# A change to a kernel

A Trainium2 kernel in raw Bass. Each change is traced through the code before it is run; then its result is given, and at the end why.

## The inputs

The reference program's inputs, by name, type and shape:

~~~text
x: float32 [64, 128, 512]
ctx_2048: float32 [64, 128, 512]
mask_BxS2_bk0: bool [64, 128]
L0_ffn_G: float32 [512, 8]
L0_ffn_gate_w: float32 [8, 64, 512]
L0_ffn_up_w: float32 [8, 64, 512]
L0_ffn_down_w: float32 [8, 512, 64]
L0_ffn_lora_A: float32 [8, 16, 512]
L0_ffn_lora_B: float32 [8, 512, 16]
~~~

## The kernel

This version passes the check below. Parts that the changes do not touch are left out, as marked.

~~~python
from contextlib import ExitStack
import numpy as np
import concourse.bass as bass
from concourse import mybir
F32 = mybir.dt.float32
F32R = mybir.dt.float32r
BF16 = mybir.dt.bfloat16
I32 = mybir.dt.int32
U32 = mybir.dt.uint32
U8 = mybir.dt.uint8
ALU = mybir.AluOpType
ACT = mybir.ActivationFunctionType
AX = mybir.AxisListType
B, S, D = 64, 128, 512
P = 128
KD = D // P
E, FE, R = 8, 64, 16
# ... lines 18 to 21 left out
TB = 4
NB = B // TB
# ... lines 24 to 29 left out
XW, SHIFT, RSTD, W1, ROW1, W2, ROW2, TOKEN = 520, 512, 513, 514, 515, 516, 517, 518
ZW = D + XW
NQ = TOK // P + EP - 1
GU = 2 * FE + R
WE = KD * GU
Q = FE // 2
KG = 3 * Q
assert 2 * R == Q
BA = 10
# ... lines 39 to 44 left out
EARLY_GROUPS = -(-KA // GB)
assert COVER <= NQ
GP = 32
SEG = 3 * E
SWEEP = B + 2
# ... lines 50 to 60 stand in the diff
CW = CT + KD * (S + E)
RO, RS = 9, 12
RI = RO + RS
IDENT, BEFORE, BASE, ROW0, LAST0, IOTA, NEXT, PART, SIGN, LOW, IDS, STRIPS, PACK = np.cumsum(
    [0, P, P, 2 * E, 2 * E, 2 * E, E, SEG, 1, 1, 1, TB, 2 * E]).tolist()
NCONST = PACK + len(GROUPS)
def xattn_moe(nc, x, cc, mask, wg, dn, dn_rest, g, consts, out):
    with ExitStack() as stack:
        def sb_of(held, name, shape, dt=F32):
            return held.enter_context(nc.sbuf_tensor(name, [P] + shape, dt))
        def sb(name, shape, dt=F32):
            return sb_of(stack, name, shape, dt)
        def sem(name):
            return stack.enter_context(nc.semaphore(name))
# ... lines 75 to 77 left out
        rd_ps = [stack.enter_context(nc.psum_tensor(f"rd{i}", [P, 1024], F32)) for i in range(2)]
        RD, RG = 256, 768
        xT_ps, sc_ps, pT_ps, rt_ps = bank0, bank1, bank2, bank3
        GMEAN, TABLES, OVER, PROD, STRIP = 128, (64, 256), 448, 0, 128
        hT_ps, gu_ps = (bank0, bank1), (bank2, rd_ps[0][:, 512:1024])
        gT_ps, y_ps = rd_ps[0][:, 0:512], (rd_ps[1][:, 0:512], rd_ps[1][:, 512:1024])
        wg_sb = sb("wg_sb", [E, WE])
        dn_a, dn_b = sb("dn_a", [E, WE], F32R), sb("dn_b", [E, WE], F32R)
        wg_flat, a_flat, b_flat = (w[:].rearrange("p e f -> p (e f)") for w in (wg_sb, dn_a, dn_b))
        g_sb, g_mean = sb("g_sb", [KD, E]), sb("g_mean", [E])
        g_strip, g_parts = sb("g_strip", [KD, GP]), sb("g_parts", [S])
        const_sb = sb("const_sb", [NCONST])
# ... lines 90 to 96 stand in the diff
        hT = sb("hT", [2, KD, P])
        avg = hT[:, 0, 0, :]
        th, gg = sb("th", [2, FE]), sb("gg", [2, KG])
        ggT_a, ggT_b = sb("ggT_a", [2, P], F32R), sb("ggT_b", [2, P], F32R)
        Z = 16
        counts, filled, n_blocks = sb("counts", [2, E], I32), sb("filled", [2, E], I32), sb("n_blocks", [2, E], I32)
        left_i, total127, filled128 = sb("left_i", [2, E], I32), sb("total127", [2, E]), sb("filled128", [2, E])
# ... lines 104 to 110 left out
        with ExitStack() as sweep:
# ... lines 112 to 114 left out
            mask_sb, any_sb = sb_of(sweep, "mask_sb", [S], U8), sb_of(sweep, "any_sb", [1])
            bias, valid = sb_of(sweep, "bias", [S + E], BF16), sb_of(sweep, "valid", [B])
# ... lines 117 to 132 left out
        def rows_of(q):
            slot = q % RI
            return z_own[:, slot, :] if slot < RO else z_shared[:, slot - RO, :]
        x1_rows = nc.dram_tensor("x1_rows", (ROWS, XW), F32).ap()
        z_rows = nc.dram_tensor("z_rows", (ROWS, ZW), F32).ap()
        x_loaded = [sem(f"x_loaded{i}") for i in range(RX)]
        cc_loaded = [sem(f"cc_loaded{i}") for i in range(RC)]
# ... lines 140 to 146 stand in the diff
        any_ready, valid_done, valid_ready, bias_ready = map(sem, ("any_ready", "valid_done", "valid_ready", "bias_ready"))
        masked_ready, prob_ready, rinv_ready = map(sem, ("masked_ready", "prob_ready", "rinv_ready"))
        pT_done, pT_ready, readout_done, x1_ready = map(sem, ("pT_done", "pT_ready", "readout_done", "x1_ready"))
        avg_set, mean_done, mean_ready, g_centred = map(sem, ("avg_set", "mean_done", "mean_ready", "g_centred"))
        strips_done, strips_ready, prod_done, prod_ready, part_ready = map(
            sem, ("strips_done", "strips_ready", "prod_done", "prod_ready", "part_ready"))
        after_set, dn_hi_set = sem("after_set"), sem("dn_hi_set")
        top_ready, which_ready, pair_ready, gap_step, turn_step, lexp_ready, hot_ready = map(
            sem, ("top_ready", "which_ready", "pair_ready", "gap_step", "turn_step", "lexp_ready", "hot_ready"))
        lsum_ready, linv_ready, count_done, place_ready, row_ready, token_ready, weight_ready = map(
            sem, ("lsum_ready", "linv_ready", "count_done", "place_ready", "row_ready", "token_ready", "weight_ready"))
        x1_scattered = [sem(f"x1_scattered{i}") for i in range(RE // TB)]
        total_done, tab_set, tab_step, table_ready, tabT_done, tabT_ready = map(
            sem, ("total_done", "tab_set", "tab_step", "table_ready", "tabT_done", "tabT_ready"))
        over_step, lanes_done, skip_ready = sem("over_step"), sem("lanes_done"), sem("skip_ready")
# ... lines 162 to 170 stand in the diff
        def down_rows(i):
            return slice(0, P) if i % 2 == 0 else slice(KG, P)
        def left(q, ring):
            return 16 * (q // ring)
# ... lines 175 to 181 left out
        def in_sweep(t, stage):
            return 0 <= t - stage < B
# ... lines 184 to 191 left out
        def _(sp):
            def load_x(n):
                if n >= RX:
                    sp.wait_ge(x1_ready, n - RX + 1)
                sp.dma_start(x_sb[:, n % RX, 0:D], x[n]).then_inc(x_loaded[n % RX], 16)
# ... lines 197 to 272 left out
        def _(pe):
            def turn_x(n):
                pe.wait_ge(xn_ready, n + 1)
                if n >= 1:
                    pe.wait_ge(xnT_ready, n)
                for k in range(KD):
                    mm = pe.transpose(xT_ps[:, k * P:(k + 1) * P], xn[:, n % 2, k * P:(k + 1) * P], ident)
                mm.then_inc(xT_done, 1)
# ... lines 281 to 283 left out
            def scores(n):
                pe.wait_ge(xnT_ready, n + 1)
                pe.wait_ge(cc_loaded[n % RC], 16 * (n // RC + 1))
                if n >= 1:
                    pe.wait_ge(masked_ready, n)
                    pe.wait_ge(part_ready, n)
                else:
                    pe.wait_ge(bias_ready, 2)
                    pe.wait_ge(before_ready, 1)
                pe.matmul(sc_ps[:, 0:S + E], tile_of[:, n:n + 1].broadcast_to([P, S]), bias[:], start=True, stop=False)
                for k in range(KD):
                    if k == KD // 2 and n >= 1:
                        turn_prob(n - 1)
                    mm = pe.matmul(sc_ps[:, 0:S + E], xnT[:, n % 2, k, :], by_feature(n, k, S + E), start=False, stop=(k == KD - 1))
                mm.then_inc(scores_done, 1)
            def strips_by_g(i):
                for n in (2 * i, 2 * i + 1):
                    pe.wait_ge(cc_loaded[n % RC], 16 * (n // RC + 1))
                if i == 0:
                    pe.wait_ge(g_centred, 2)
                else:
                    pe.wait_ge(x1_ready, 2 * i - 1)
                for k in range(0, KD, 2):
                    for j in range(4):
                        mm = pe.matmul(rd_ps[0][j * GP:(j + 1) * GP, STRIP:STRIP + S], g_strip[:, k + j % 2, :], by_feature(2 * i + j // 2, k + j % 2, S),
                                       start=(k == 0), stop=(k == KD - 2))
                mm.then_inc(strips_done, 1)
            def context_by_g(i):
                pe.wait_ge(strips_ready, i + 1)
                pe.matmul(rd_ps[0][:, PROD:PROD + 2 * E], g_parts[:], const_sb[:, STRIPS:STRIPS + 2 * E], start=True, stop=True).then_inc(prod_done, 1)
            def mean_g():
                pe.wait_ge(avg_set, 1)
                pe.wait_ge(g_loaded, 16)
                for k in range(KD):
                    mm = pe.matmul(pT_ps[:, GMEAN:GMEAN + E], avg, g_sb[:, k, :], start=(k == 0), stop=(k == KD - 1))
                mm.then_inc(mean_done, 1)
            def turn_prob(n):
                pe.wait_ge(prob_ready, n + 1)
                if n >= 1:
                    pe.wait_ge(pT_ready, n)
                pe.transpose(pT_ps[:, 0:S], prob[:, n % 2, :], ident).then_inc(pT_done, 1)
            def readout(n):
                pe.wait_ge(pT_ready, n + 1)
                pe.wait_ge(prod_ready, n // 2 + 1)
                if n >= 2:
                    pe.wait_ge(x1_ready, n - 1)
                pe.matmul(rd_ps[n % 2][:, RD:512], pT[:, n % 2, :], cc_sb[:, n % RC, 0:512 - RD], start=True, stop=True)
                pe.matmul(rd_ps[n % 2][:, 512:RG + E], pT[:, n % 2, :], cc_sb[:, n % RC, 512 - RD:CT], start=True, stop=True).then_inc(readout_done, 1)
            def add_rest(m):
                pe.wait_ge(place_ready, m + 1)
# ... lines 334 to 340 left out
            def rank(m):
                counted, chosen = rt_ps[:, 0:TB * 2 * E], hot[:, m % 2, :, :].rearrange("p b f -> p (b f)")
                pe.wait_ge(hot_ready, m + 1)
                if m == 0:
                    pe.wait_ge(before_ready, 3)
# ... lines 346 to 356 left out
            def total(m):
                add_rest(m - 1).then_inc(total_done, 1)
            def turn_table(i):
                (lo, hi), (first, last) = blocks_of(i), groups_of(i)
                pe.wait_ge(table_ready, 2 * i + 2)
                for k in range(4):
                    what = const_sb[:, PACK + first:PACK + last] if k < 2 else ident[:, lo:hi]
                    at = TABLES[i] + (k * (last - first) if k < 2 else 2 * (last - first) + (k - 2) * (hi - lo))
                    mm = pe.matmul(rt_ps[:, at:at + what.shape[1]], table[:, k:k + 1].broadcast_to([P, P]), what, start=False, stop=True, skip_group_check=True)
                mm.then_inc(tabT_done, 1)
# ... lines 367 to 400 stand in the diff
                else:
                    pe.wait_ge(row_loaded[q % RI], 16 * (q // RI + 1))
                if q >= 2:
                    pe.wait_ge(hT_ready, q - 1)
                for k in range(KD):
                    mm = pe.transpose(hT_ps[q % 2][:, k * P:(k + 1) * P], rows_of(q)[:, k * P:(k + 1) * P], ident)
                mm.then_inc(hT_done, 1)
            word = {}
            def expert_at(q):
                k, at = divmod(q, NQ)
                g = next(i for i, group in enumerate(GROUPS) if at in group)
                if q == 0:
                    pe.wait_ge(tabT_ready, 1)
                if q == KA:
                    pe.wait_ge(tabT_ready, 2)
# ... lines 416 to 421 stand in the diff
                    pe.wait_ge(gg_ready, q - 1)
                for k in range(KD):
                    mm = pe.matmul(gu_ps[q % 2][:, 0:GU], hT[:, q % 2, k, :], wg_flat[:, bass.ds(at + k * GU, GU)], start=(k == 0), stop=(k == KD - 1))
                mm.then_inc(gu_done, 1)
            def turn_gated(q):
                pe.wait_ge(gg_ready, q + 1)
                if q >= 1:
                    pe.wait_ge(lo_ready, q)
                pe.transpose(gT_ps[0:KG, 0:P], gg[:, q % 2, :], ident).then_inc(ggT_done, 1)
# ... lines 431 to 455 stand in the diff
                if gated is not None:
                    turn_gated(gated)
                if back is not None:
                    down(back, experts.pop(back))
                if t == RANKED:
                    rank(NB - 1)
                if t == SHARED:
# ... lines 463 to 465 left out
                if t == SKIP:
                    pe.wait_ge(over_step, 9)
                    pe.wait_ge(tabT_ready, 2)
                    pe.matmul(rt_ps[:, OVER:OVER + 2 * (COVER - KA)], ones[:], lanes[:].rearrange("p k q -> p (k q)"), start=False, stop=True, skip_group_check=True).then_inc(lanes_done, 1)
        @block.scalar
        def _(act):
            def keep_xT(n):
# ... lines 473 to 475 left out
                act.copy(xnT[:, n % 2, :, :], xT_ps[:].rearrange("p (k s) -> p k s", k=KD)).then_inc(xnT_ready, 1)
            def keep_pT(n):
# ... lines 478 to 480 left out
                act.activation(pT[:, n % 2, :], pT_ps[:, 0:S], ACT.Copy, scale=valid[:, n:n + 1]).then_inc(pT_ready, 1)
            def keep_strips(i):
# ... lines 483 to 485 left out
                act.copy(g_parts[:], rd_ps[0][:, STRIP:STRIP + S]).then_inc(strips_ready, 1)
            def keep_prod(i):
                slot = 2 * i % RC
                act.wait_ge(prod_done, i + 1)
                act.copy(cc_sb[:, slot:slot + 2, CG:CT], rd_ps[0][:, PROD:PROD + 2 * E].rearrange("p (n e) -> p n e", n=2)).then_inc(prod_ready, 1)
            def normalise_x(n):
# ... lines 492 to 498 left out
                act.activation(xn[:, n % 2, :], x_sb[:, n % RX, 0:D], ACT.Identity, scale=norm[:, m % 2, 0, b, 1:2],
                               bias=norm[:, m % 2, 0, b, 0:1]).then_inc(xn_ready, 1)
            def down_hi(i):
                act.wait_ge(dn_loaded, 16 * (i + 1))
                if i >= 2:
                    act.wait_ge(dn_ready, i - 1)
# ... lines 505 to 507 left out
                act.activation(dn_hi[own, i % 2, :].bitcast(F32R), dn_part(i)[own, :].bitcast(F32), ACT.Copy, scale=const_sb[own, SIGN:SIGN + 1]).then_inc(dn_hi_ready, 1)
            def down_same(i):
                act.wait_ge(dn_ready, i)
                act.copy(dn_part(i)[0:KG, :], dn_part(i - 1)[0:KG, :].bitcast(F32)).then_inc(dn_low_left, 1)
            def down_left(i):
                act.wait_ge(dn_hi_ready, i + 1)
                act.activation(dn_part(i).bitcast(F32), dn_part(i).bitcast(F32), ACT.Copy, scale=const_sb[:, LOW:LOW + 1]).then_inc(dn_low_left, 1)
            def softmax_exp(n):
# ... lines 516 to 519 left out
                act.activation(prob[:, n % 2, :], masked[:, n % 2, :], ACT.Exp, scale=-1.0, bias=rowmin[:, n % 2, :],
                               accum_out=rowsum[:, n % 2, :]).then_inc(prob_ready, 1)
            def keep_part(n):
                m, b = divmod(n, TB)
                act.wait_ge(scores_done, n + 1)
                act.activation(x_sb[:, n % RX, D:D + E], sc_ps[:, S:S + E], ACT.Copy, scale=std1[:, m % 2, b:b + 1]).then_inc(part_ready, 1)
            def router_exp(m):
# ... lines 527 to 532 stand in the diff
            act.wait_ge(const_loaded, 16)
            act.copy(tile_of[:], ident[:, 0:B]).then_inc(before_ready, 1)
            act.copy(before[:], const_sb[:, BEFORE:BEFORE + P]).then_inc(before_ready, 1)
            act.copy(base[:], const_sb[:, BASE:BASE + 2 * E]).then_inc(before_ready, 1)
            normalise_x(0)
            act.wait_ge(valid_done, 1)
            act.copy(valid[:], rt_ps[:, 0:B]).then_inc(valid_ready, 1)
            act.wait_ge(valid_ready, 1)
# ... lines 541 to 546 stand in the diff
                    keep_part(t - 1)
                if in_sweep(t, 2) and t % 2 == 0:
                    keep_prod((t - 2) // 2)
                if t + 2 in SUMS_AT:
                    down_hi(SUMS_AT.index(t + 2))
                if t in SUMS_AT:
                    i = SUMS_AT.index(t)
                    if i % 2 == 0:
                        down_left(i)
                    else:
                        down_same(i)
                if in_sweep(t, 0):
# ... lines 559 to 578 stand in the diff
                    act.wait_ge(t1_ready, q - 1)
                act.activation(th[:, q % 2, :], gu_ps[q % 2][:, 0:FE], ACT.Tanh, scale=0.5).then_inc(th_ready, 1)
            def gated_hi(q):
                act.wait_ge(ggT_done, q + 1)
# ... lines 583 to 595 stand in the diff
                if later is not None and later < NQ:
                    normalise(later)
                if t == SHARED - 1:
                    router_exp(NB - 1)
        @block.vector
        def _(dve):
            def early_stats(n):
# ... lines 603 to 605 left out
                dve.bn_stats(st1[:, n % 2, :], x_sb[:, n % RX, 0:D]).then_inc(st1_done, 1)
# ... lines 607 to 609 left out
            def stats_x(n):
# ... lines 611 to 614 left out
                dve.bn_stats(stats[:, (m - 1) % 2, 0, b, :], x_sb[:, n % RX, 0:D]).then_inc(x_stats, 1)
            def kinds(j):
                return slice(0 if j + 1 < NB else 1, 2)
            def moment_sums(j):
                of = stats[:, j % 2, kinds(j), :, :]
                if j + 1 < NB:
                    dve.wait_ge(x_stats, TB * j)
                dve.wait_ge(x1_stats, TB * j)
                if j == 1:
                    dve.wait_ge(early_step, 5 * len(early))
                else:
                    dve.wait_ge(norm_step, 3 * (j - 1))
                    dve.wait_ge(x_norm_ready, 2 * min(j - 1, NB - 2))
                dve.tensor_tensor(apart[:, kinds(j), :], of[:, :, :, 1], of[:, :, :, 4], ALU.subtract).then_inc(moment, 1)
                dve.tensor_tensor(means[:, kinds(j), :], of[:, :, :, 1], of[:, :, :, 4], ALU.add).then_inc(moment, 1)
                dve.tensor_tensor(sums[:, kinds(j), :], of[:, :, :, 2], of[:, :, :, 5], ALU.add).then_inc(moment, 1)
            def moment_square(j):
                dve.wait_ge(moment, MOMENTS * (j - 1) + 1)
                dve.scalar_tensor_tensor(out=apart[:, kinds(j), :], in0=apart[:, kinds(j), :], scalar=D / 4.0, in1=apart[:, kinds(j), :],
                                         op0=ALU.mult, op1=ALU.mult).then_inc(moment, 1)
            def moment_add(j):
                dve.wait_ge(moment, MOMENTS * (j - 1) + 4)
                dve.tensor_tensor(sums[:, kinds(j), :], sums[:, kinds(j), :], apart[:, kinds(j), :], ALU.add).then_inc(moment, 1)
            def moment_var(j):
                dve.wait_ge(moment, MOMENTS * (j - 1) + 5)
                dve.tensor_scalar(var[:, kinds(j), :], sums[:, kinds(j), :], 1.0 / D, EPS, ALU.mult, ALU.add).then_inc(moment, 1)
# ... lines 641 to 676 left out
            def stats_x1(n):
                m, b = divmod(n, TB)
                dve.wait_ge(x1_ready, n + 1)
                if m >= 2 and b == 0:
                    dve.wait_ge(moment, MOMENTS * (m - 1))
                dve.bn_stats(stats[:, (m + 1) % 2, 1, b, :], xe[:, n % RE, 0:D]).then_inc(x1_stats, 1)
# ... lines 683 to 691 left out
            def which_best(n):
                m, b = divmod(n, TB)
                dve.wait_ge(top_ready, n + 1)
                if m >= 2 and b == 0:
                    dve.wait_ge(pair_ready, m - 1)
                dve.max_index(which[:, m % 2, b, :], top[:, m % 2, b, :], xe[:, n % RE, D:D + E]).then_inc(which_ready, 1)
            def choose_pair(m):
                first, second = which[:, m % 2, :, 0], which[:, m % 2, :, 1]
                dve.wait_ge(which_ready, TB * m + TB)
                if m >= 1:
                    dve.wait_ge(turn_step, 2 * m)
                    dve.wait_ge(hot_ready, m)
                dve.tensor_tensor(pair[:, :, 0], first, second, ALU.min)
                dve.tensor_tensor(pair[:, :, 1], first, second, ALU.max)
                dve.tensor_tensor(turned[:], first, second, ALU.is_gt).then_inc(pair_ready, 1)
            def choose_hot(m):
                dve.wait_ge(pair_ready, m + 1)
                if m >= 2:
                    dve.wait_ge(count_done, m)
                dve.tensor_tensor(hot[:, m % 2, :, :].rearrange("p b (k e) -> p b k e", k=2),
                                  pair[:].rearrange("p b (k o) -> p b k o", o=1).broadcast_to([P, TB, 2, E]),
                                  const_sb[:, IOTA:IOTA + E].rearrange("p (b k e) -> p b k e", b=1, k=1).broadcast_to([P, TB, 2, E]),
                                  ALU.is_equal).then_inc(hot_ready, 1)
# ... lines 715 to 755 left out
            def early_scan():
                dve.wait_ge(tab_step, 2)
                dve.tensor_scalar(scan[0][:, :, Z:Z + E], filled[:], 1.0, None, ALU.mult).then_inc(tab_step, 1)
                dve.tensor_scalar(filled128[:], filled[:], -float(P), None, ALU.mult).then_inc(tab_step, 1)
# ... lines 760 to 768 left out
            def late_count():
                dve.wait_ge(tab_step, 19)
                dve.tensor_scalar(n_left[:], n_blocks[:], 1.0, None, ALU.mult).then_inc(tab_step, 1)
# ... lines 772 to 782 left out
            def keep_skip():
                dve.wait_ge(lanes_done, 1)
                dve.tensor_scalar(skip[:].rearrange("p k q -> p (k q)"), rt_ps[:, OVER:OVER + 2 * (COVER - KA)], q_here, float(ROWS),
                                  ALU.is_gt, ALU.mult).then_inc(skip_ready, 1)
            def keep_table(i):
# ... lines 788 to 790 left out
                dve.tensor_copy(packed[KEPT:KEPT + 1, :, first:last], rt_ps[KEPT:KEPT + 1, TABLES[i]:at].rearrange("p (k g) -> p k g", k=2))
                dve.tensor_copy(first_row[KEPT:KEPT + 1, :, lo:hi],
                                rt_ps[KEPT:KEPT + 1, at:at + 2 * (hi - lo)].rearrange("p (k q) -> p k q", k=2)).then_inc(tabT_ready, 1)
            dve.memset(zeros[:], 0.0)
            dve.memset(g_strip[:, :, E:GP], 0.0).then_inc(g_centred, 1)
            dve.memset(scan[0][:], 0.0).then_inc(tab_set, 1)
# ... lines 797 to 802 stand in the diff
            early_mean(1)
            mask_rows()
            for n in (2, 3):
                early_stats(n)
                early_mean(n)
            for t in range(SWEEP):
# ... lines 809 to 863 left out
                if t == 1:
                    dve.wait_ge(tab_set, 4)
                    dve.wait_ge(const_loaded, 16)
                    dve.tensor_copy(starts[:, :, 0:E], per_pass(ROW0, E)).then_inc(tab_set, 1)
                if in_sweep(t, 2):
                    best(t - 2)
                if t % TB == 2 and t // TB + 1 in range(2, NB):
                    x_norm(t // TB + 1)
                if in_sweep(t, 8) and (t - 8) % TB == 0:
# ... lines 873 to 886 stand in the diff
                return rows.rearrange("p (i c) -> p i c", c=Q)
            def gated(q):
                j = q % 2
                dve.wait_ge(th_ready, q + 1)
                if q >= 2:
                    dve.wait_ge(gg_ready, q - 1)
                dve.scalar_tensor_tensor(out=halves(t1[:, j, :])[:, 0:3:2, :], in0=halves(th[:, j, :]), scalar=1.0, in1=halves(gu_ps[j][:, 0:FE]),
                                         op0=ALU.add, op1=ALU.mult).then_inc(t1_ready, 1)
                dve.wait_ge(t1_ready, q + 1)
                if q >= 2:
# ... lines 897 to 910 stand in the diff
                dve.wait_ge(y_done, q + 1)
                if KA <= at < COVER:
                    dve.wait_ge(skip_ready, 1)
                    place_at = row[:, to:to + 1].bitcast(I32)
# ... lines 915 to 924 stand in the diff
                    gated_again(part)
                if back is not None:
                    add_expert(back)
                if t == RANKED + 1:
                    locate_place(NB - 1)
                    locate_row(NB - 1)
# ... lines 931 to 951 left out
        def _(pool):
            def early_norms(i):
# ... lines 954 to 959 left out
                pool.tensor_scalar(neg[:, 0, b], mv[:, m, b, 0], -1.0, None, ALU.mult).then_inc(early_step, 1)
                pool.wait_ge(early_step, done + 2)
                pool.tensor_tensor(norm[:, m, 0, b, 1], var[:, 0, b], nhalf[:, 0, b], ALU.pow).then_inc(early_step, 1)
# ... lines 963 to 969 left out
            def norms(m):
# ... lines 971 to 975 left out
                pool.tensor_scalar(neg[:, 1, :], means[:, 1, :], -0.5, None, ALU.mult).then_inc(norm_step, 1)
                pool.tensor_tensor(xe[:, own, RSTD], var[:, 1, :], nhalf[:, 1, :], ALU.pow).then_inc(norm_step, 1)
                pool.wait_ge(norm_step, 3 * m + 2)
                pool.tensor_tensor(xe[:, own, SHIFT], neg[:, 1, :], xe[:, own, RSTD], ALU.mult).then_inc(norm_step, 1)
            def number(m):
                own = slice(TB * m % RE, TB * m % RE + TB)
                pool.tensor_scalar(xe[:, own, TOKEN].bitcast(I32), const_sb[:, IDS:IDS + TB], float(TB * P * m), None, ALU.add).then_inc(token_ready, 1)
            def gaps(m):
# ... lines 984 to 988 left out
                pool.tensor_tensor(lexp[:, :, 0:E], mine, mine[:, :, 0:1].broadcast_to([P, TB, E]), ALU.subtract).then_inc(gap_step, 1)
                pool.wait_ge(gap_step, 2 * m + 1)
                pool.tensor_tensor(lexp[:, :, 0:E], lexp[:, :, 0:E], xe[:, own, RSTD:RSTD + 1].broadcast_to([P, TB, E]), ALU.mult).then_inc(gap_step, 1)
            def rows_at(row, at):
                return bass.IndirectOffsetOnAxis(ap=row[:, at:at + 1].bitcast(I32), axis=0)
            def turn_gaps(m):
                pool.wait_ge(gap_step, 2 * m + 2)
                pool.wait_ge(pair_ready, m + 1)
                pool.tensor_tensor(lexp[:, :, E], lexp[:, :, 1], turned[:], ALU.mult).then_inc(turn_step, 1)
                pool.wait_ge(turn_step, 2 * m + 1)
                pool.tensor_tensor(lexp[:, :, E + 1], lexp[:, :, 1], lexp[:, :, E], ALU.subtract).then_inc(turn_step, 1)
            def scatter_x1(n):
                m, row = n // TB, xe[:, n % RE, :]
                pool.wait_ge(row_ready, m + 1)
                pool.wait_ge(norm_step, 3 * m + 3)
                pool.wait_ge(token_ready, m + 1)
                pool.wait_ge(weight_ready, m + 1)
                pool.indirect_dma_start(out=x1_rows[:, :], out_offset=rows_at(row, ROW1), in_=row, in_offset=None,
                                        bounds_check=ROWS - 1, oob_is_err=False).then_inc(x1_scattered[m % (RE // TB)], 16)
            def down_parts(i):
# ... lines 1009 to 1014 stand in the diff
                if q < NQ:
                    pool.indirect_dma_start(out=z_rows[:, :], out_offset=rows_at(row, D + ROW2), in_=row, in_offset=None,
                                            bounds_check=ROWS - 1, oob_is_err=False).then_inc(row_left[q % RI], 16)
                else:
                    pool.indirect_dma_start(out=out[:, :], out_offset=rows_at(row, D + TOKEN), in_=row[:, D:2 * D], in_offset=None,
                                            bounds_check=TOK - 1, oob_is_err=False).then_inc(row_left[q % RI], 16)
# ... lines 1021 to 1027 left out
            def early_past():
                pool.wait_ge(tab_step, 7)
                pool.tensor_scalar(past[:, :, 0:E], scan[1][:, :, Z:Z + E], q_here, None, ALU.is_le).then_inc(tab_step, 1)
                pool.tensor_scalar(row_at[:, :, 0:E + 1], scan[1][:, :, Z - 1:Z + E], q_here, -float(P), ALU.subtract, ALU.mult).then_inc(tab_step, 1)
            def early_rows():
                pool.wait_ge(tab_step, 9)
                pool.tensor_tensor(row_at[:, :, 0:E + 1], row_at[:, :, 0:E + 1], starts[:, :, 0:E + 1], ALU.add).then_inc(tab_step, 1)
                pool.tensor_tensor(picked[:, :, 0:E], past[:, :, 0:E], const_sb[:, NEXT:NEXT + E].rearrange("p (k e) -> p k e", k=1).broadcast_to([P, 2, E]),
                                   ALU.mult).then_inc(tab_step, 1)
            def early_jump():
# ... lines 1038 to 1040 left out
                pool.tensor_tensor(jump[:, :, 0:E], jump[:, :, 0:E], past[:, :, 0:E], ALU.mult).then_inc(tab_step, 1)
            def early_table():
                pool.wait_ge(tab_step, 15)
                pool.tensor_tensor(jumps[:], jumps[:], row_at[:, :, 0], ALU.add).then_inc(tab_step, 1)
                pool.tensor_scalar(table[:, 0:2], expert[:], 1.0, None, ALU.mult).then_inc(table_ready, 1)
                pool.wait_ge(tab_step, 16)
                pool.tensor_scalar(table[:, 2:4], jumps[:], float(NOWHERE), None, ALU.min).then_inc(table_ready, 1)
            def late_one():
                pool.wait_ge(tab_step, 20)
                pool.tensor_scalar(scan[0][:, :, one], filled128[:], -1.0 / P, None, ALU.mult).then_inc(tab_step, 1)
# ... lines 1051 to 1069 left out
            def late_past():
                pool.wait_ge(tab_step, 33)
                pool.tensor_scalar(past[:], scan[1][:, :, Z:Z + SEG], q_here, None, ALU.is_le).then_inc(tab_step, 1)
                pool.tensor_scalar(row_at[:], scan[1][:, :, Z - 1:Z + SEG], q_here, -float(P), ALU.subtract, ALU.mult).then_inc(tab_step, 1)
            def late_rows():
                pool.wait_ge(tab_step, 35)
                pool.tensor_tensor(row_at[:], row_at[:], starts[:], ALU.add).then_inc(tab_step, 1)
                pool.tensor_tensor(picked[:], past[:], const_sb[:, NEXT:NEXT + SEG].rearrange("p (k e) -> p k e", k=1).broadcast_to([P, 2, SEG]),
                                   ALU.mult).then_inc(tab_step, 1)
            def late_jump():
# ... lines 1080 to 1082 left out
                pool.tensor_tensor(jump[:], jump[:], past[:], ALU.mult).then_inc(tab_step, 1)
            def late_table():
                pool.wait_ge(tab_step, 41)
                pool.tensor_tensor(jumps[:], jumps[:], row_at[:, :, 0], ALU.add).then_inc(tab_step, 1)
                pool.tensor_scalar(table[:, 0:2], expert[:], 1.0, None, ALU.mult).then_inc(table_ready, 1)
# ... lines 1088 to 1092 left out
            def overlap_jump():
# ... lines 1094 to 1096 left out
                pool.tensor_tensor(jump[:], jump[:], past[:], ALU.mult).then_inc(over_step, 1)
# ... lines 1098 to 1102 left out
                pool.tensor_scalar(over[:], over[:], 0.0, float(P), ALU.max, ALU.min).then_inc(over_step, 1)
            def overlap_lanes():
                pool.wait_ge(over_step, 7)
                for k in range(2):
# ... lines 1107 to 1115 stand in the diff
            pool.wait_ge(pad_set, 1)
            pool.wait_ge(const_loaded, 16)
            pool.tensor_scalar(after[:], const_sb[:, BEFORE:BEFORE + P], -1.0, 1.0, ALU.mult, ALU.add).then_inc(after_set, 1)
            pool.tensor_scalar(pad[:, D + ROW2:D + TOKEN + 1].bitcast(I32), const_sb[:, PART:PART + 1].broadcast_to([P, 2]), float(ROWS), None, ALU.add).then_inc(pad_set, 1)
            for t in range(SWEEP):
                if in_sweep(t, 10):
                    pool.wait_ge(x1_ready, min(t - 2, B))
                    scatter_x1(t - 10)
                if in_sweep(t, 9) and (t - 9) % TB == 0:
                    number((t - 9) // TB)
                if t % TB == 2 and t // TB + 1 in range(2, NB):
                    x_scale(t // TB + 1)
                if in_sweep(t, 6) and (t - 6) % TB == 0:
                    norms((t - 6) // TB)
# ... lines 1130 to 1137 stand in the diff
                if t == TALLY + 3:
                    early_step_of(1)
                if t == TALLY + 4:
                    early_step_of(2)
                    early_past()
                if t == TALLY + 5:
                    early_rows()
# ... lines 1145 to 1160 stand in the diff
                if q == COUNTED + 2:
                    late_others()
                if q == COUNTED + 3:
                    late_starts()
                if q == COUNTED + 4:
# ... lines 1166 to 1189 left out
def kernel(x, ctx_2048, mask_BxS2_bk0, L0_ffn_G, L0_ffn_gate_w, L0_ffn_up_w, L0_ffn_down_w, L0_ffn_lora_A, L0_ffn_lora_B):
# ... lines 1191 to 1199 left out
    into = np.concatenate([gate, up[:, :Q], lora_a, up[:, Q:]], 1)
    into = into.transpose(2, 0, 1).reshape(KD, P, E, GU).transpose(1, 2, 0, 3).reshape(P, E, KD * GU)
# ... lines 1202 to 1229 left out
~~~

## The check

Each version is built for the chip and then run in the instruction-level simulator with its race detector on. The run must end, and the outputs must be finite and agree with the reference within bounds. A version can fail by a data race, a semaphore race, a deadlock, NaN or inf, wrong values, a read of memory that it has not written, or a refusal by the build. The simulator fills memory that was never written with NaN and refuses most reads of bytes that still belong to an earlier tile. The race detector takes semaphore waits and drains, with what follows from them, as order. Queue order serves between TensorE's matmuls and transposes, except in the row-tile case below; on another engine it does not order a compute instruction's write after an earlier compute instruction's read, whatever the distance. It also counts as data races, when nothing orders them, two engines on one PSUM bank and 32-partition quadrant, reads included; two matmuls from different row tiles of one tiling mode into one bank and quadrant; and two Pool instructions in which different Q7 cores both read or both write the same 16 partitions, the cores being counted from each operand's start partition. A wait on an engine's compute instruction covers its earlier compute instructions. Most reads of SBUF or PSUM bytes last written under another tensor's name are refused, padding included.

## Change 1, to the kernel above

~~~diff
--- before.py
+++ after.py
@@ -50,11 +50,14 @@
 WARM = 44, 12
 SUMS_AT = sorted([*range(TB * 2 + 3, B, TB), TB * 4, TB * 5])
 assert len(SUMS_AT) == 2 * E
+ADDED_AT = [t + 1 for t in SUMS_AT]
+ROWS_AT = [2, 5, 18, 22]
+RESTS_AT = [2, 3, 4, 5, 6, 7, 18, 22, 23]
 PADDED_AT = [6, 7, 8, 8, 9, 9, 10, 11]
 assert len(PADDED_AT) == E
 TICKS = 2 * NQ + 3
 TALLY, EARLY_TABLE = TB * BA + 4, TB * BA + 14
-RANKED, SHARED, COUNTED, SUMMED, TABLE, OVERLAP, SKIP = 1, 5, 7, 21, 25, 26, 30
+RANKED, SHARED, COUNTED, SUMMED, TABLE, OVERLAP, SKIP = 2, 5, 7, 21, 25, 26, 30
 RX, RC, RE = 11, 6, 16
 assert RC % 2 == 0
 CG, CT = D, D + E
@@ -90,7 +93,7 @@
         ident = const_sb[:, IDENT:IDENT + P]
         before, after, ones, tile_of = sb("before", [P], BF16), sb("after", [P], BF16), sb("ones", [P], BF16), sb("tile_of", [B], BF16)
         base = sb("base", [2 * E], BF16)
-        nhalf = sb("nhalf", [2, TB])
+        nhalf, pause = sb("nhalf", [2, TB]), sb("pause", [2, 2])
         pad, zeros = sb("pad", [ZW]), sb("zeros", [S])
         t1 = sb("t1", [2, KG])
         z_own = sb("z_own", [RO, ZW])
@@ -140,7 +143,7 @@
         const_loaded, g_loaded, wg_loaded, dn_loaded, dn_hi_ready, dn_low_left, dn_ready = map(
             sem, ("const_loaded", "g_loaded", "wg_loaded", "dn_loaded", "dn_hi_ready", "dn_low_left", "dn_ready"))
         mask_loaded = sem("mask_loaded")
-        set_up, ones_set, pad_set, before_ready = sem("set_up"), sem("ones_set"), sem("pad_set"), sem("before_ready")
+        rested, set_up, ones_set, pad_set, before_ready = sem("rested"), sem("set_up"), sem("ones_set"), sem("pad_set"), sem("before_ready")
         st1_done, mv1_ready, early_step, norm_step, xn_ready = map(sem, ("st1_done", "mv1_ready", "early_step", "norm_step", "xn_ready"))
         x_stats, x1_stats, moment, x_scale_ready, x_norm_ready = map(sem, ("x_stats", "x1_stats", "moment", "x_scale_ready", "x_norm_ready"))
         xT_done, xnT_ready, scores_done = map(sem, ("xT_done", "xnT_ready", "scores_done"))
@@ -162,9 +165,9 @@
         padded = [sem(f"padded{k}") for k in range(2)]
         row_loaded = [sem(f"row_loaded{i}") for i in range(RI)]
         row_left = [sem(f"row_left{i}") for i in range(RI)]
-        h_ready, hT_done, hT_ready, gu_done, th_ready, t1_ready, gg_ready, ggT_done, hi_ready, lo_ready, again, y_done, z_ready = map(
+        h_ready, hT_done, hT_ready, gu_done, th_ready, t1_ready, gg_ready, ggT_done, hi_ready, lo_ready, again_hi, again_lo, y_done, z_ready = map(
             sem, ("h_ready", "hT_done", "hT_ready", "gu_done", "th_ready", "t1_ready", "gg_ready", "ggT_done", "hi_ready", "lo_ready",
-                  "again", "y_done", "z_ready"))
+                  "again_hi", "again_lo", "y_done", "z_ready"))
         MOMENTS = 6
         def dn_part(i):
             return (dn_a, dn_b)[i % 2][:, i // 2, 0:D]
@@ -367,34 +370,6 @@
             def warm_up(n):
                 for _ in range(n):
                     pe.matmul(rd_ps[1][:, 512:512 + P], ones[:], ones[:], start=True, stop=True)
-            pe.wait_ge(ones_set, 1)
-            warm_up(WARM[0])
-            pe.wait_ge(const_loaded, 16)
-            pe.wait_ge(any_ready, 1)
-            pe.matmul(rt_ps[:, 0:B], any_sb[0:B, :].broadcast_to([B, P]), ident[0:B, 0:B], start=True, stop=True).then_inc(valid_done, 1)
-            warm_up(WARM[1])
-            for t in range(SWEEP):
-                if in_sweep(t, 1):
-                    scores(t - 1)
-                if t == 1:
-                    mean_g()
-                if t == B + 1:
-                    turn_prob(B - 1)
-                if in_sweep(t, 2) and t % 2 == 0:
-                    context_by_g((t - 2) // 2)
-                if in_sweep(t, 0):
-                    turn_x(t)
-                if in_sweep(t, 2):
-                    readout(t - 2)
-                if in_sweep(t, 1) and t % 2 == 1:
-                    strips_by_g((t - 1) // 2)
-                if in_sweep(t, 7) and (t - 7) % TB == 0:
-                    rank((t - 7) // TB)
-                if t == TALLY:
-                    total(BA)
-                if t == EARLY_TABLE:
-                    pe.wait_ge(place_ready, BA + 2)
-                    turn_table(0)
             def turn_h(q):
                 if q < NQ:
                     pe.wait_ge(h_ready, q + 1)
@@ -416,6 +391,37 @@
                 if at == GROUPS[g].start:
                     word[0] = pe.value_load(packed[KEPT:KEPT + 1, k, g:g + 1], min_val=0, max_val=(1 << EB * GB) - 1)
                 return pe.snap(word[0] // (1 << EB * (at - GROUPS[g].start)) % (1 << EB) * WE, min_val=0, max_val=(E - 1) * WE)
+            pe.wait_ge(ones_set, 1)
+            warm_up(WARM[0])
+            pe.wait_ge(const_loaded, 16)
+            pe.wait_ge(any_ready, 1)
+            pe.matmul(rt_ps[:, 0:B], any_sb[0:B, :].broadcast_to([B, P]), ident[0:B, 0:B], start=True, stop=True).then_inc(valid_done, 1)
+            warm_up(WARM[1])
+            for t in range(SWEEP):
+                if in_sweep(t, 1):
+                    scores(t - 1)
+                if t == 1:
+                    mean_g()
+                if t == B + 1:
+                    turn_prob(B - 1)
+                if in_sweep(t, 2) and t % 2 == 0:
+                    context_by_g((t - 2) // 2)
+                if in_sweep(t, 0):
+                    turn_x(t)
+                if t == B:
+                    experts = {0: expert_at(0)}
+                    turn_h(0)
+                if in_sweep(t, 2):
+                    readout(t - 2)
+                if in_sweep(t, 1) and t % 2 == 1:
+                    strips_by_g((t - 1) // 2)
+                if in_sweep(t, 7) and (t - 7) % TB == 0:
+                    rank((t - 7) // TB)
+                if t == TALLY:
+                    total(BA)
+                if t == EARLY_TABLE:
+                    pe.wait_ge(place_ready, BA + 2)
+                    turn_table(0)
             def gate_up(q, at):
                 pe.wait_ge(hT_ready, q + 1)
                 if q >= 2:
@@ -431,25 +437,26 @@
             def down(q, at):
                 j = q % 2
                 pe.wait_ge(lo_ready, q + 1)
-                pe.wait_ge(again, q + 1)
+                pe.wait_ge(again_hi, q + 1)
+                pe.wait_ge(again_lo, q + 1)
                 if q >= 2:
                     pe.wait_ge(z_ready, q - 1)
                 pe.matmul(y_ps[j][:], ggT_a[:, j, :], a_flat[:, bass.ds(at, D)], start=True, stop=False)
                 pe.matmul(y_ps[j][:], ggT_b[:, j, :], b_flat[:, bass.ds(at, D)], start=False, stop=True).then_inc(y_done, 1)
             pe.wait_ge(wg_loaded, 16 * E)
-            pe.wait_ge(dn_ready, 2 * E)
-            experts = {0: expert_at(0)}
             for t in range(TICKS):
                 turn, into, gated, back = (in_tick(t, i) for i in range(4))
-                if t == 1:
-                    pe.wait_ge(part_ready, B)
                 if t == 2:
                     pe.wait_ge(x1_ready, B - 1)
                 if t == 3:
                     pe.wait_ge(x1_ready, B)
-                if turn is not None:
+                    pe.wait_ge(dn_ready, 2 * E)
+                if t == 1:
+                    gate_up(into, experts[into])
+                    pe.wait_ge(part_ready, B)
+                if turn is not None and t >= 1:
                     turn_h(turn)
-                if into is not None:
+                if into is not None and t != 1:
                     gate_up(into, experts[into])
                 if t + 1 < 2 * NQ:
                     experts[t + 1] = expert_at(t + 1)
@@ -527,6 +534,16 @@
                 act.wait_ge(gap_step, 2 * m + 2)
                 act.wait_ge(turn_step, 2 * m + 2)
                 act.activation(lexp[:], lexp[:], ACT.Exp).then_inc(lexp_ready, 1)
+            def normalise(q):
+                row = rows_of(q)
+                act.wait_ge(row_loaded[q % RI], 16 * (q // RI + 1))
+                act.activation(row[:, 0:D], row[:, D:2 * D], ACT.Identity, scale=row[:, D + RSTD:D + RSTD + 1],
+                               bias=row[:, D + SHIFT:D + SHIFT + 1]).then_inc(h_ready, 1)
+            def keep_hT(q):
+                act.wait_ge(hT_done, q + 1)
+                if q >= 2:
+                    act.wait_ge(gu_done, q - 1)
+                act.copy(hT[:, q % 2, :, :], hT_ps[q % 2][:].rearrange("p (k s) -> p k s", k=KD)).then_inc(hT_ready, 1)
             act.dma_start(mask_sb[0:B, :], mask).then_inc(mask_loaded, 16)
             act.dma_start(const_sb[:], consts).then_inc(const_loaded, 16)
             act.dma_start(g_sb[:], g).then_inc(g_loaded, 16)
@@ -541,6 +558,8 @@
             for t in range(SWEEP):
                 if in_sweep(t, 2) and t % 2 == 0:
                     keep_strips((t - 2) // 2)
+                if t == B:
+                    normalise(0)
                 if in_sweep(t, 2):
                     keep_pT(t - 2)
                 if in_sweep(t, 1):
@@ -559,20 +578,12 @@
                     keep_xT(t)
                 if in_sweep(t, 1):
                     softmax_exp(t - 1)
+                if t == B:
+                    keep_hT(0)
                 if in_sweep(t, -1):
                     normalise_x(t + 1)
                 if in_sweep(t, 8) and (t - 8) % TB == 0:
                     router_exp((t - 8) // TB)
-            def normalise(q):
-                row = rows_of(q)
-                act.wait_ge(row_loaded[q % RI], 16 * (q // RI + 1))
-                act.activation(row[:, 0:D], row[:, D:2 * D], ACT.Identity, scale=row[:, D + RSTD:D + RSTD + 1],
-                               bias=row[:, D + SHIFT:D + SHIFT + 1]).then_inc(h_ready, 1)
-            def keep_hT(q):
-                act.wait_ge(hT_done, q + 1)
-                if q >= 2:
-                    act.wait_ge(gu_done, q - 1)
-                act.copy(hT[:, q % 2, :, :], hT_ps[q % 2][:].rearrange("p (k s) -> p k s", k=KD)).then_inc(hT_ready, 1)
             def half_tanh(q):
                 act.wait_ge(gu_done, q + 1)
                 if q >= 2:
@@ -583,13 +594,16 @@
                 if q >= 2:
                     act.wait_ge(y_done, q - 1)
                 act.copy(ggT_a[0:KG, q % 2, :], gT_ps[0:KG, 0:P]).then_inc(hi_ready, 1)
-            normalise(0)
+                act.wait_ge(hi_ready, q + 1)
+                act.copy(ggT_a[KG:P, q % 2, :], ggT_a[0:Q, q % 2, :].bitcast(F32)).then_inc(again_hi, 1)
             normalise(1)
             for t in range(TICKS):
                 turn, into, gated, later = (in_tick(t, i) for i in (0, 1, 2, -2))
-                if turn is not None:
+                if t == 1:
+                    half_tanh(into)
+                if turn is not None and t >= 1:
                     keep_hT(turn)
-                if into is not None:
+                if into is not None and t != 1:
                     half_tanh(into)
                 if gated is not None:
                     gated_hi(gated)
@@ -797,6 +811,7 @@
             dve.memset(scan[1][:], 0.0).then_inc(tab_set, 1)
             dve.memset(starts[:], float(NOWHERE)).then_inc(tab_set, 1)
             dve.memset(bounds[:], 0.0).then_inc(tab_set, 1)
+            dve.memset(t1[:, :, Q:2 * Q], 2.0)
             early_stats(0)
             early_mean(0)
             early_stats(1)
@@ -873,14 +888,6 @@
                     weigh_sum((t - 8) // TB)
                 if t == EARLY_TABLE:
                     keep_table(0)
-            which_best(B - 1)
-            stats_x1(B - 1)
-            choose_pair(NB - 1)
-            moment_sums(NB)
-            choose_hot(NB - 1)
-            moment_square(NB)
-            moment_add(NB)
-            moment_var(NB)
             def twice(rows):
                 return bass.AP(tensor=rows.tensor, offset=rows.offset, ap=[list(rows.ap[0]), [Q, 2], [1, Q + R]])
             def halves(rows):
@@ -897,14 +904,22 @@
                     dve.wait_ge(ggT_done, q - 1)
                 dve.tensor_tensor(gg[:, j, :].rearrange("p (i c) -> p i c", i=2), t1[:, j, :].rearrange("p (i c) -> p i c", i=2),
                                   twice(gu_ps[j][:, FE:GU]), ALU.mult).then_inc(gg_ready, 1)
+            gated(0)
+            which_best(B - 1)
+            stats_x1(B - 1)
+            choose_pair(NB - 1)
+            moment_sums(NB)
+            choose_hot(NB - 1)
+            moment_square(NB)
+            moment_add(NB)
+            moment_var(NB)
             def gated_lo(q):
                 dve.wait_ge(hi_ready, q + 1)
                 if q >= 2:
                     dve.wait_ge(y_done, q - 1)
                 dve.tensor_tensor(ggT_b[0:KG, q % 2, :], gT_ps[0:KG, 0:P], ggT_a[0:KG, q % 2, :].bitcast(F32), ALU.subtract).then_inc(lo_ready, 1)
             def gated_again(q):
-                dve.tensor_copy(ggT_a[KG:P, q % 2, :], ggT_a[0:Q, q % 2, :].bitcast(F32))
-                dve.tensor_copy(ggT_b[KG:P, q % 2, :], ggT_a[2 * Q:KG, q % 2, :].bitcast(F32)).then_inc(again, 1)
+                dve.tensor_copy(ggT_b[KG:P, q % 2, :], ggT_a[2 * Q:KG, q % 2, :].bitcast(F32)).then_inc(again_lo, 1)
             def add_expert(q):
                 (k, at), row = divmod(q, NQ), rows_of(q)
                 weight, to = D + (W1, W2)[k], D + (ROW2, TOKEN)[k]
@@ -915,10 +930,9 @@
                     dve.tensor_tensor(place_at, place_at, skip[:, k, at - KA:at - KA + 1], ALU.add)
                 dve.scalar_tensor_tensor(out=row[:, D:2 * D], in0=y_ps[q % 2][:], scalar=row[:, weight:weight + 1], in1=row[:, D:2 * D],
                                          op0=ALU.mult, op1=ALU.add).then_inc(z_ready, 1)
-            dve.memset(t1[:, :, Q:2 * Q], 2.0)
             for t in range(TICKS):
                 into, part, back = (in_tick(t, i) for i in (1, 2, 3))
-                if into is not None:
+                if into is not None and t >= 2:
                     gated(into)
                 if part is not None:
                     gated_lo(part)
@@ -1009,6 +1023,12 @@
                 pool.wait_ge(dn_low_left, i + 1)
                 pool.wait_ge(dn_hi_ready, i + 1)
                 pool.tensor_tensor(dn_part(i), dn_part(i).bitcast(F32), dn_hi[:, i % 2, :], ALU.add).then_inc(dn_ready, 1)
+            def rest(i):
+                if i >= 1:
+                    pool.wait_ge(rested, 2 * i)
+                pool.tensor_tensor(pause[:, 1, :], pause[:, 0, :], pause[:, 0, :], ALU.mult).then_inc(rested, 1)
+                pool.wait_ge(rested, 2 * i + 1)
+                pool.tensor_tensor(pause[:, 0, :], pause[:, 1, :], pause[:, 1, :], ALU.mult).then_inc(rested, 1)
             def scatter_block(q):
                 row = rows_of(q)
                 pool.wait_ge(z_ready, q + 1)
@@ -1107,9 +1127,10 @@
                     pool.tensor_scalar(lanes[:, k, :], ident[:, KA:COVER], over[:, k:k + 1], None, ALU.mult).then_inc(over_step, 1)
             pool.memset(ones[:], 1.0).then_inc(ones_set, 1)
             pool.memset(nhalf[:], -0.5).then_inc(set_up, 1)
+            pool.memset(pause[:], 1.0).then_inc(set_up, 1)
             pool.memset(avg, 1.0 / D).then_inc(avg_set, 1)
             pool.memset(pad[:], 0.0).then_inc(pad_set, 1)
-            pool.wait_ge(set_up, 1)
+            pool.wait_ge(set_up, 2)
             for i in range(len(early)):
                 early_norms(i)
             pool.memset(dn_hi[:, 1, :], 0.0).then_inc(dn_hi_set, 1)
@@ -1130,8 +1151,8 @@
                 if in_sweep(t, 7) and (t - 7) % TB == 0:
                     gaps((t - 7) // TB)
                     turn_gaps((t - 7) // TB)
-                if t in SUMS_AT:
-                    down_parts(SUMS_AT.index(t))
+                if t in ADDED_AT:
+                    down_parts(ADDED_AT.index(t))
                 if t == TALLY + 2:
                     pool.wait_ge(tab_set, 5)
                     early_step_of(0)
@@ -1145,16 +1166,23 @@
                     early_jump()
                 if t == TALLY + 8:
                     early_table()
-            for n in range(SWEEP - 10, B - TB):
-                scatter_x1(n)
+            rests = iter(range(2 * len(RESTS_AT) + TB))
+            last = range(SWEEP - 10, B - TB)
+            scatter_x1(last[0])
+            rest(next(rests))
+            scatter_x1(last[1])
             norms(NB - 1)
-            number(NB - 1)
+            scatter_x1(last[2])
             gaps(NB - 1)
+            scatter_x1(last[3])
             turn_gaps(NB - 1)
             for q in range(2 * NQ):
                 scatter_block(q)
-                if q % 3 == 2 and q // 3 in range(TB):
-                    scatter_x1(B - TB + q // 3)
+                if q in RESTS_AT:
+                    rest(next(rests))
+                if q in ROWS_AT:
+                    scatter_x1(B - TB + ROWS_AT.index(q))
+                    rest(next(rests))
                 if q == COUNTED + 1:
                     late_one()
                     late_two()
~~~

### Trace

1. Hunks in order.
   - Constants: `ADDED_AT`, `ROWS_AT`, `RESTS_AT` are new; `RANKED` goes from 1 to 2.
   - SBUF: new tensor `pause` [2, 2].
   - Semaphores: new `rested`; `again` splits into `again_hi` and `again_lo`.
   - PE: the sweep moves below `turn_h` and `expert_at`; `expert_at(0)` and `turn_h(0)` run at t == B; `down` waits on two semaphores; the `dn_ready` wait moves to t == 3; `gate_up(0)` goes ahead of the `part_ready` wait.
   - ACT: `normalise` and `keep_hT` are defined earlier, with q = 0 inside the sweep; `half_tanh(0)` precedes `keep_hT(1)`; `gated_hi` gains a copy into `ggT_a[KG:P]`.
   - DVE: the `t1` memset moves early; `gated(0)` goes ahead of the tail statistics; `gated_again` loses one copy.
   - Pool: `rest`, a `pause` memset, `set_up` waited at 2, `down_parts` at `ADDED_AT`; the tail interleaves scatters with `norms`, `gaps` and `turn_gaps`, drops a `number(NB - 1)` line, and schedules the last scatters by `ROWS_AT`.

2. PE at t = 64. `experts = {0: expert_at(0)}` waits `tabT_ready` 1. The increment comes from `keep_table(0)` on DVE at `EARLY_TABLE` = 44 + 14 = 58, fed by `turn_table(0)` at PE t = 58. Both precede t = 64 in their queues. `turn_h(0)` waits `h_ready` 1, from ACT's `normalise(0)` at ACT t = 64, which waits only `row_loaded[0]`. The SP load lines are left out, so its exact gating cannot be followed.

3. Is bank0 still in use when `turn_h(0)` writes it as `hT_ps[0]`? Its other user is `xT_ps`, last written by `turn_x(63)` and last read by `keep_xT(63)` at ACT t = 63. `normalise(0)` comes later on ACT, and a wait on its `h_ready` covers the earlier copy. The bank is free.

4. `hT[:, 0, 0, :]` is also `avg`, read by `mean_g` at PE t = 1. `keep_hT(0)` waits `hT_done` 1, a later PE instruction, so the overwrite is ordered.

5. `gate_up(0)` writes bank2, which was `pT_ps`. The last ACT reader is `keep_pT(63)` at t = 65. PE's `readout(63)` at t = 65 has `pe.wait_ge(pT_ready, n + 1)` = 64 before `gate_up(0)` is issued. That line orders it. `turn_h(1)` writes bank1, the former `sc_ps`, after `part_ready` 64; `turn_prob(63)` has waited `prob_ready` 64, which follows the masked read.

6. Does the order at tick 1 make a circle? PE: `gate_up(0)` (needs `hT_ready` 1), `part_ready` 64, `turn_h(1)`. ACT: `half_tanh(0)` (needs `gu_done` 1), then `keep_hT(1)`. DVE: `gated(0)` (needs `th_ready` 1), then `choose_hot(15)`. PE `rank(15)` at t = 2 needs `hot_ready` 16, which comes after `gated(0)`. No circle appears among these three engines.

7. `t1` has its own storage, and `dve.memset(t1[:, :, Q:2 * Q], 2.0)` covers the part that `gated` does not write. `gated` then waits `t1_ready`, an increment on a later DVE instruction, so the memset is covered.

8. The ACT copy in `gated_hi` waits `hi_ready` q + 1, its source having just been written, and has passed `y_done` q - 1 for the slot's former reader. `down` waits `again_hi` and `again_lo`, both at q + 1; one increment per q goes to each. DVE only reads `ggT_a[2Q:KG]` under its `hi_ready` wait. Partition starts are 0, 64 and 96. Nothing is left unordered here.

9. `down_parts` at `ADDED_AT`: `SUMS_AT` starts 11, 15, 16, 19, 20, ... and ends at 63, so the last addition is at t = 64 < 66, and all 16 run. At ACT t = 16, `down_same` or `down_left` of i = 2 can need `dn_ready` at most 2; Pool supplies the additions for i = 0 and 1 at t = 12 and 16, on waits served by ACT's i = 0 and 1 work, which precede. The chain goes forward.

10. `rest(i)`: `pause` is written by the second `set_up` memset, and `pool.wait_ge(set_up, 2)` covers it. Each `rest` adds two to `rested`, with waits 2i and 2i + 1. The iterator holds 2*9 + 4 = 22 indices; the uses are 1 + 9 + 4 = 14. All operands are on partitions 0 to 127, so each Q7 core keeps its own partitions.

11. `last = range(SWEEP - 10, B - TB)` = 56, 57, 58, 59: four scatters, all with m = 14. They need `row_ready`, `token_ready` and `weight_ready` at 15 and `norm_step` at 45. `token_ready` comes from `number(m)`. In the sweep: `if in_sweep(t, 9) and (t - 9) % TB == 0: number((t - 9) // TB)`. t runs to 65. First trip: t = 9, m = 0. A middle trip: t = 37, m = 7. Last trip: t = 65, 65 - 9 = 56, m = 14. So the sweep gives 15 increments, and the four scatters pass this wait.

12. Who numbers m = 15? It would come at t = 69, outside the sweep. The earlier tail had `number(NB - 1)`; the new tail has `norms(NB - 1)`, `gaps(NB - 1)` and `turn_gaps(NB - 1)` and no `number`. Is it put back where it is needed? The printed loop body holds `scatter_block(q)`, `rest`, `scatter_x1` and the `COUNTED` steps, none of which calls it. The rest of the loop is left out and unchanged by the diff.

13. Following the need: at q = 2, `2 in ROWS_AT`, so `scatter_x1(60)` runs with m = 60 // 4 = 15. It executes `pool.wait_ge(token_ready, m + 1)` = 16. The only printed increment is `.then_inc(token_ready, 1)` in `number`, run 15 times. The semaphore stays at 15, and Pool, whose queue is in order, can issue nothing after that wait.

14. What hangs with it: the scatters of n = 60 to 63 never run, nor `scatter_block(3)` onward, nor the late table steps at `COUNTED + 1` = 8 and later. `late_table` never raises `table_ready`, so PE's wait for `tabT_ready` 2 at q = KA cannot be met. No other engine is seen to raise `token_ready`. Even without the wait, column `TOKEN` of the last four rows would not get the ids of m = 15.

15. Weighing: the PSUM handovers, the `ggT_a` copy, the pauses and the tick order close. The missing `number(NB - 1)` leaves `token_ready` at 15 against a wait of 16, on every schedule. No race or bad operand was found that comes before it. The forecast is a hang on Pool at `scatter_x1(60)`.

Verdict before the run: it deadlocks (chance of passing: 4 in 100).

### Result

The version deadlocked.

~~~text
DeadlockException: Deadlock detected!
simulate(): machine quiescent with 8 timeline(s) still parked — deadlock:
  Core 0: PL is stuck at I-19814 (EventSemaphore, just before kernel.py:1020): token_ready (Sem177) is 15 and must be >= 16. Everything found on this core that adds to it has run; PL I-19746 (TensorScalarPtr, kernel.py:996) is the last in program order.
  Core 0: DVE is stuck at I-17337 (TensorReduce, kernel.py:788): tab_step (Sem185) is 20 and must be >= 39. PL I-19878 (TensorScalarPtr, kernel.py:1070) would add 1, but comes 33 instructions after I-19814, where PL is stuck; 21 more instructions would add to it.
  Core 0: PE is stuck at I-5844 (EventSemaphore, just before kernel.py:436): gg_ready (Sem242) is 21 and must be >= 22. DVE I-17344 (TensorTensor, kernel.py:905) would add 1, but comes 5 instructions after I-17337, where DVE is stuck; 118 more instructions would add to it.
  Core 0: ACT is stuck at I-13757 (Activation, kernel.py:540): row_loaded3 (Sem197) is 16 and must be >= 32. SP I-693 (DMACopy, kernel.py:247) would add 16, but comes 1 instruction after I-20552, where SP is stuck; 5 more instructions would add to it.
  Core 0: SP is stuck at I-20552 (FusedRegOps, just before kernel.py:247): row_left3 (Sem218) is 0 and must be >= 16. PL I-19825 (DMACopy, kernel.py:1036) would add 16, but comes 6 instructions after I-19814, where PL is stuck; 6 more instructions would add to it.
~~~

## Trying a fix

Steps 11 to 13 found this: Pool (PL) stops at I-19814, before kernel.py:1020, with `token_ready` 15 against 16, and I-19746 is the last increment. A repair must supply `number(NB - 1)` before `scatter_x1(60)`; after `turn_gaps(NB - 1)` keeps the sweep's order.

~~~diff
--- before.py
+++ after.py
@@ -1177,4 +1177,5 @@
             scatter_x1(last[3])
             turn_gaps(NB - 1)
+            number(NB - 1)
             for q in range(2 * NQ):
                 scatter_block(q)
~~~

The restored call makes the sixteenth increment of `token_ready` before the loop reaches `scatter_x1(60)`, and writes `TOKEN` for the last four rows. It follows every wait for 15, so it cannot disturb them, and `norms(NB - 1)` precedes it as in the sweep. Slots 12 to 15 are apart from those of rows 56 to 59. What remains is a fault later than q = 2, likely in the left-out loads that depend on the scatters now moved to q = 18 and 22. Chance of passing: 87 in 100.

The patched version passed the check.

The patched version passes, which confirms the missing call and shows that the loads feared in the forecast raise no fault in the simulator; it was not run on a chip. The patch cures the fault: it adds the increment and writes the `TOKEN` ids, with no new wait. It gives up nothing of the change. By the count, any place on Pool after `norms(NB - 1)` and before `scatter_x1(60)` would serve. That the write into slots 12 to 15 comes after the scatters of rows 44 to 47 have read them rests on waits in left-out lines; the passing run found no race there.

## Why change 1 failed

The deciding rule comes from the code and the message: a wait above the total of all increments never passes. Before the change, the tail's own `number(NB - 1)` made up for the sweep ending before t = 69. A chip would hang too, since the count is the program's own; the Trainium skill's page on debugging hangs lists an unsatisfiable semaphore wait as a usual cause.

The trace in hindsight. The verdict was right, and by the real cause. Steps 11 to 13 decided it, and their numbers hold on a recount, as do the 14 uses of `rest`. Step 2 has a false number: `EARLY_TABLE` is `TB * BA + 14` = 40 + 14 = 54, not 58 (44 is `TALLY`), so `turn_table(0)` and `keep_table(0)` run at t = 54; they still precede t = 64, so its conclusion stands. Step 8 leaves out that `gated_lo` reads `ggT_a[0:KG]` as well; that read stands under the same `hi_ready` wait, so its conclusion is unchanged. Step 2 also left the SP gating open, and step 9 relied on partly unprinted ACT waits; the patched version shows that neither deadlocks there. Step 12 noted that the rest of the tail loop is left out; the message closes this, since everything found that adds to `token_ready` had run. Step 14's stall of later table work agrees with DVE parked on `tab_step`. No second fault was named, and the patched version shows none.

To carry over. When a tail that finishes what a loop starts is rewritten, list each call it made for the indices that the loop leaves over and count each semaphore's increments against its highest wait.
